# A change to a kernel

A Trainium2 kernel in raw Bass. Each change is traced through the code before it is run; then its result is given, and at the end why.

## The inputs

The reference program's inputs, by name, type and shape:

~~~text
L0_attn_a_hidden_states: float32 [8, 1024, 128]
L0_attn_a_conv_w: float32 [128, 4]
L0_attn_a_Wq: float32 [128, 64]
L0_attn_a_Wk: float32 [128, 64]
L0_attn_a_Wv: float32 [128, 128]
L0_attn_a_Wb: float32 [128, 4]
L0_attn_a_Wg: float32 [128, 128]
L0_attn_a_norm_w: float32 [32]
L0_attn_a_Wo: float32 [128, 128]
L0_attn_b_W_rkv: float32 [128, 384]
L0_attn_b_b_rkv: float32 [384]
L0_attn_b_W_o: float32 [128, 128]
L0_attn_b_b_o: float32 [128]
L0_attn_b_nu_log: float32 [128]
L0_attn_b_gamma_log: float32 [128]
L0_ffn_router_w: float32 [8, 128]
L0_ffn_w_fc: float32 [8, 128, 512]
L0_ffn_b_fc: float32 [8, 512]
L0_ffn_w_proj: float32 [8, 512, 128]
L0_ffn_b_proj: float32 [8, 128]
~~~

## The kernel

This version passes the check below. Parts that the changes do not touch are left out, as marked.

~~~python
from contextlib import ExitStack
import concourse.bass as bass
from concourse import mybir
F32 = mybir.dt.float32
F32R = mybir.dt.float32r
U32 = mybir.dt.uint32
ALU = mybir.AluOpType
ACT = mybir.ActivationFunctionType
AXX = mybir.AxisListType.X
P = 128
D = 128
HEADS = 4
DK = 16
DKP = 32
DV = 32
RH = DV + DK
C = 32
Q = P // C
SUB = 16
LN_EPS = 1e-5
RMS_EPS = 1e-5
NORM_MIN_SQ = 1e-24
E_CONST = 2.718281828459045
def bc(ap, axis, n):
    v = ap.unsqueeze(axis)
    shape = list(v.shape)
    shape[axis] = n
    return v.to_broadcast(shape)
class Chain:
    def __init__(self, eng, sem):
        self.eng, self.sem, self.base, self.k = eng, sem, 0, 0
    def mark(self, ins):
        ins.then_inc(self.sem, 1)
        self.k += 1
        return self.k
    def link(self, ins):
        self.mark(ins)
        self.wait()
    def wait(self, k=None):
        self.eng.wait_ge(self.sem, self.base + (self.k if k is None else k))
    def enter(self, i, per):
        self.done, self.per, self.k = self.base + self.k, per, 0
        self.base = i * per + self.done
    def leave(self, n):
        assert self.k == self.per, f"{self.k} links in the body, {self.per} stated"
        self.base, self.k = self.done + n * self.per, 0
def hybrid_kernel(nc, ap, out, phases=4):
    B, L, _ = ap["hidden"].shape
    NB = B * L // P
    BPB = L // P
    E, _, HID = ap["w_fc"].shape
    HC = HID // P
    GB = 4
    GT = GB * P
    NG = NB // GB
    GPB = BPB // GB
    assert GPB == 2
    NPROJ = 2 * HEADS * DK + 2 * HEADS * DV + HEADS
    KW = HEADS * DK
    KQ, V0, G0, B0 = 2 * HEADS * DK, 2 * HEADS * DK, 2 * HEADS * DK + HEADS * DV, NPROJ - HEADS
    ctx = ExitStack()
    with ctx:
        delta_ctx = ExitStack()
        def sb(name, shape, dt=F32):
            return ctx.enter_context(nc.sbuf_tensor(name, [P] + shape, dt))
        def sb1(name, shape, dt=F32):
            return delta_ctx.enter_context(nc.sbuf_tensor(name, [P] + shape, dt))
        def sem(name):
            return ctx.enter_context(nc.semaphore(name))
        ps = ctx.enter_context(nc.psum_tensor("ps", [P, 8, 512], F32))
        x = sb("x", [NB, D])
        ident = sb("ident", [P])
        bd = sb("bd", [HEADS * DV])
        m_p = sb("m_p", [C])
        neg_half = sb("neg_half", [NB])
# ... lines 76 to 80 left out
        wo = sb("wo", [D])
        normw = sb("normw", [DV])
        w_rkv = sb("w_rkv", [3 * D])
        b_rkv = sb("b_rkv", [3])
# ... lines 85 to 102 left out
        hT = sb1("hT", [L])
        kqv = sb1("kqv", [BPB, G0])
        gs = sb1("gs", [BPB, HEADS * DV])
        th = sb1("th", [BPB, HEADS])
        beta = sb1("beta", [BPB, HEADS])
# ... lines 108 to 112 left out
        R = sb1("R", [BPB, HEADS, RH])
        kqT = sb1("kqT", [BPB, 2, P])
        gp = sb1("gp", [BPB, HEADS, C])
        n_c = sb1("n_c", [BPB, HEADS, C])
        sq = n_c[:, :, :, :].rearrange("p n h j -> p n (h j)")
        n_p = sb1("n_p", [C, C])
        t_p = sb1("t_p", [C, C])
        prod = sb1("prod", [2, SUB, SUB])
        prod2 = sb1("prod2", [SUB, C])
        t_c = n_p[:, :, :].rearrange("p (n h) i -> p n h i", h=HEADS)
        t_bd = sb1("t_bd", [BPB, HEADS, P])
        p_bd = sb1("p_bd", [BPB, HEADS, P])
# ... lines 125 to 127 left out
        qp = sb1("qp", [2, KW])
        m_gs = sb1("m_gs", [BPB, HEADS * DV])
        uw = sb1("uw", [BPB, HEADS, RH])
        wk = sb1("wk", [BPB, KW])
        puw = sb1("puw", [BPB, HEADS, RH])
        qpT = sb1("qpT", [BPB, P])
        c_kn = sb1("c_kn", [BPB, KW])
        c_gs = sb1("c_gs", [BPB, HEADS * DV])
        NS = 8
        A = sb1("A", [NS, KW])
        S = sb1("S", [NS, HEADS * DV])
        o = sb1("o", [BPB, HEADS * DV])
        osq = sb1("osq", [GB, P])
        ro = sb1("ro", [2, GB * HEADS])
        oT = sb1("oT", [GT])
        def diagonal_blocks(t, i, what):
            start, dims = {
                "lm -> ml": (0, [[1, i], [C, i]]),
                "row": (i, [[C, i]]),
                "row out": (C * i, [[1, i]]),
            }[what]
            return bass.AP(tensor=t[:, :, :].tensor, offset=t[:, :, :].offset + start,
                           ap=[list(t[:, :, :].ap[0]), [SUB * C + SUB, 2]] + dims)
# ... lines 151 to 178 left out
        sel = sb("sel", [E, P], F32R)
        raw = [w[:, :, :].rearrange("p a c -> p (a c)")[:, k * L:(k + 1) * L] for w in (w_fc, w_pr)
               for k in range(E * HID // L)]
        l_yT, l_k, l_kv, l_u2, l_u1, l_r = raw[:6]
        SEMS = {}
        def s(name):
            if name not in SEMS:
                SEMS[name] = sem(name)
            return SEMS[name]
        block = ctx.enter_context(nc.Block())
        out_v = out.rearrange("b (n p) c -> p (b n) c", p=P)
        x_v = ap["hidden"].rearrange("b (n p) c -> b p n c", p=P)
        NCH = BPB * Q
        NPAIR = BPB // 2
        L_VAR, L_RSTD, L_Y, L_T, L_CONV = 1, 2, 4, 9, 32
        A_PROJ, A_NORM, A_KN, A_R, A_KQT, A_GRAM = 0, 8, 20, 22, 26, 33
        B_COPY, B_PBD, B_INV, B_TC, B_TBD, B_CKN = 16, 20, 1, 32, 33, 31
        B_APPLY, C_APPLY = ((0, 35), (1, 38)), ((2, 9), (3, 12))
        C_POST = (17, 33)
        SLOTS = C_POST[-1] + 9
        BK_O, BK_P, BK_B, BK_A = 4, 5, 6, 7
        def spread(act, ring, src, count):
            for q in range(Q):
                r = slice(C * q, C * q + C)
                ins = act.copy(ring[r, :, :, r], src[r])
            ins.then_inc(count, 1)
        N_W = 18
        @block.sync
        def _(sp):
            sp.dma_start(x[:, 0:BPB, :], x_v[0]).then_inc(s("x_in"), 16)
            kw = HEADS * DK
            vw = HEADS * DV
            loads = [
                (conv_w[:, :], ap["conv_w"]),
                (w_all[:, 0:kw], ap["Wk"]), (w_all[:, kw:2 * kw], ap["Wq"]),
                (w_all[:, V0:V0 + vw], ap["Wv"]), (w_all[:, G0:G0 + vw], ap["Wg"]),
                (w_all[:, B0:NPROJ], ap["Wb"]), (wo[:, :], ap["Wo"]),
                (normw[:, :], ap["norm_w"].partition_broadcast(P)),
                (w_rkv[:, :], ap["W_rkv"]), (b_rkv[:, :], ap["b_rkv"].rearrange("(t p) -> p t", p=P)),
                (w_o[:, :], ap["W_o"]), (bo_row[0:1, :], ap["b_o"].rearrange("(a n) -> a n", a=1)),
# ... lines 219 to 240 left out
            if phases >= 4:
                with sp.Fori(0, NG) as g:
                    sp.wait_ge(s("moe1_x"), g + 1)
                    sp.dma_start(out_v[:, bass.ds(g * GB, GB), :], x[:, bass.ds(g * GB, GB), :]).then_inc(s("stored"), 16)
            else:
                sp.wait_ge(s("phase_done"), phases)
                with sp.Fori(0, NG) as g:
# ... lines 248 to 250 left out
        def _(pool):
# ... lines 252 to 274 left out
            ch.link(pool.affine_select(out=by_head, in_=by_head, compare_op=ALU.is_ge, fill=0.0,
                                       base=0, pattern=[[-DK, HEADS], [0, DV]], channel_multiplier=1))
            ch.link(pool.affine_select(out=by_head, in_=by_head, compare_op=ALU.is_ge, fill=0.0,
                                       base=DK - 1, pattern=[[DK, HEADS], [0, DV]], channel_multiplier=-1))
            for q in range(Q):
                r = slice(C * q, C * q + C)
                ins = pool.affine_select(out=m_p[r, :], in_=m_p[r, :], compare_op=ALU.is_ge, fill=0.0,
                                         base=0, pattern=[[1, C]], channel_multiplier=-1)
            ch.link(ins)
            ch.eng.sem_inc(s("consts"), 1)
            pool.wait_ge(s("w_in"), 16 * N_W)
            pool.tensor_tensor(lam[:, 2:3], e_col[:, :], nu_col[:, :], ALU.pow)
# ... lines 287 to 292 left out
            def carry_wait(k, done, count):
                pool.wait_ge(done, count)
                pool.tensor_tensor(pool_unused[:, k:k + 1], e_col[:, :], e_col[:, :], ALU.mult)
            def stage_l(b, t):
                if t == L_RSTD:
                    pool.wait_ge(s("d_var"), b + 1)
                    pool.tensor_tensor(rstd[:, :], rstd[:, :], neg_half[:, 0:BPB], ALU.pow).then_inc(s("d_rstd"), 1)
            def stage_a(b, t):
                if t == A_NORM + 5:
                    pool.wait_ge(s("d_ss"), b + 1)
                    pool.tensor_tensor(rn[:, :, :], ss[:, :, :],
                                       neg_half[:, 0:2 * HEADS * BPB].rearrange("p (n h) -> p n h", n=BPB),
                                       ALU.pow).then_inc(s("d_rn"), 1)
            def stage_b(b, t):
                if t == 0:
                    pool.wait_ge(s("d_kqv"), (b + 1) * BPB)
                    pool.wait_ge(s("d_cgs"), b)
                    carry_wait(0, s("d_mgs"), b)
                    pool.tensor_copy(m_gs[:, :, :], gs[:, :, :]).then_inc(s("d_mgs"), 1)
                if t == B_COPY:
                    pool.wait_ge(s("d_kn"), 2 * (b + 1))
                    pool.wait_ge(s("d_ckn"), b)
                    pool.wait_ge(s("d_qp"), b * NPAIR)
                    carry_wait(3, s("d_bkq"), b)
                    pool.tensor_copy(b_kn[:, :, :].rearrange("p n (h d) -> p n h d", h=HEADS), kn[:, :, :, 0:DK])
                    pool.tensor_copy(b_qn[:, :, :].rearrange("p n (h d) -> p n h d", h=HEADS), qn[:, :, :, 0:DK])\
                        .then_inc(s("d_bkq"), 1)
                if t == B_CKN:
                    pool.wait_ge(s("d_bkq"), b + 1)
                    pool.wait_ge(s("d_prep"), b * NCH)
                    carry_wait(1, s("d_ckn"), b)
                    pool.tensor_copy(c_kn[:, :, :], b_kn[:, :, :])\
                        .then_inc(s("d_ckn"), 1)
            def stage_c(b, t):
                if t == 0:
                    pool.wait_ge(s("d_mgs"), b + 1)
                    pool.wait_ge(s("d_og"), b * GPB)
                    carry_wait(2, s("d_cgs"), b)
                    pool.tensor_copy(c_gs[:, :, :], m_gs[:, :, :]).then_inc(s("d_cgs"), 1)
                for half, t0 in enumerate(C_POST):
                    if t == t0 + 2:
                        pool.wait_ge(s("d_oss"), b * GPB + half + 1)
                        pool.tensor_tensor(ro[:, half], ro[:, half], neg_half[:, 0:GB * HEADS], ALU.pow)\
                            .then_inc(s("d_ro"), 1)
            for t in range(SLOTS):
                stage_l(0, t)
            for t in range(SLOTS):
                stage_a(0, t)
                stage_l(1, t)
            for t in range(SLOTS):
                stage_b(0, t)
                stage_a(1, t)
                stage_l(2, t)
            with pool.Fori(0, B - 3) as i:
                for t in range(SLOTS):
                    stage_c(i, t)
                    stage_b(i + 1, t)
                    stage_a(i + 2, t)
                    stage_l(i + 3, t)
# ... lines 352 to 360 left out
            def moe_pool(m):
                with pool.Fori(0, NG) as g:
                    pool.wait_ge(s(f"moe{m}_var"), g + 1)
                    pool.tensor_tensor(rstd[:, 0:GB], rstd[:, 0:GB], neg_half[:, 0:GB], ALU.pow)\
                        .then_inc(s(f"moe{m}_rstd"), 1)
# ... lines 366 to 374 left out
        def _(ve):
            ch = Chain(ve, s("ve_chain"))
            def carry_wait():
                ve.memset(unused[:, :], 0.0)
            def variances(n0, nb, var_sem):
                for j in range(nb):
                    ins = ve.bn_stats(stats[:, j, :], x[:, bass.ds(n0 + j, 1), :].rearrange("p a c -> p (a c)"))
                ch.link(ins)
                carry_wait()
                for j in range(nb):
                    ins = ve.bn_aggr(mv[:, j, :], stats[:, j, :])
                ch.link(ins)
                ve.tensor_scalar(rstd[:, 0:nb], mv[:, 0:nb, 1], LN_EPS, None, ALU.add).then_inc(s(var_sem), 1)
            def normalise(n0, nb, rstd_sem, rstd_at, y_sem):
                ve.wait_ge(s(rstd_sem), rstd_at)
                for j in range(nb):
                    ve.tensor_scalar(y[:, j, :], x[:, bass.ds(n0 + j, 1), :].rearrange("p a c -> p (a c)"),
                                     mv[:, j, 0:1], rstd[:, j:j + 1], ALU.subtract, ALU.mult).then_inc(s(y_sem), 1)
            ve.wait_ge(s("consts"), 1)
            ve.wait_ge(s("w_in"), 16 * N_W)
            LINKS_A, LINKS_B, LINKS_C = 2 + 2 * 3 + 4 + 1, 1 + 2 * (C - 1), 2 * 4
            marks = {}
            def stage_l(b, t):
                if t == L_VAR:
                    ve.wait_ge(s("x_in"), 16 * b + 16)
                    variances(b * BPB, BPB, "d_var")
                if t == L_Y:
                    normalise(b * BPB, BPB, "d_rstd", b + 1, "d_y")
                half, k = divmod(t - L_CONV, 4)
                if 0 <= half < GPB:
                    cv = hT[:, half * GT:(half + 1) * GT]
                    src = yT[:, half * GT + k:half * GT + k + GT]
                    if k == 0:
                        ve.wait_ge(s("d_yT"), b * GPB + GPB)
                        marks["conv"] = ch.mark(ve.tensor_scalar(cv, src, conv_w[:, 0:1], None, ALU.mult))
                    else:
                        ch.wait(marks["conv"])
                        ins = ve.scalar_tensor_tensor(cv, src, conv_w[:, k:k + 1], cv, ALU.mult, ALU.add)
                        if k < 3:
                            marks["conv"] = ch.mark(ins)
                        else:
                            ins.then_inc(s("d_conv"), 1)
            def stage_a(b, t):
                for half in range(GPB):
                    hb = slice(half * GB, (half + 1) * GB)
                    if t == A_NORM + half:
                        ve.wait_ge(s("d_kqv"), b * BPB + (half + 1) * GB)
                        marks["sq", half] = ch.mark(ve.tensor_tensor(sq[:, hb], kqv[:, hb, 0:KQ], kqv[:, hb, 0:KQ], ALU.mult))
                    if t == A_NORM + 2 + half:
                        ch.wait(marks["sq", half])
                        marks["ss"] = ch.mark(ve.tensor_reduce(ss[:, hb], sq[:, hb].rearrange("p n (h d) -> p n h d", d=DK),
                                                               AXX, ALU.add))
                if t == A_NORM + 4:
                    ch.wait(marks["ss"])
                    ve.tensor_scalar(ss[:, :, :], ss[:, :, :], NORM_MIN_SQ, None, ALU.max).then_inc(s("d_ss"), 1)
                for k, (dst, c0, h0) in enumerate(((kn, 0, 0), (qn, HEADS * DK, HEADS))):
                    if t == A_KN + k:
                        ve.wait_ge(s("d_rn"), b + 1)
                        ve.wait_ge(s("d_bkq"), b)
                        ve.tensor_tensor(dst[:, :, :, 0:DK],
                                         kqv[:, :, c0:c0 + HEADS * DK].rearrange("p n (h d) -> p n h d", d=DK),
                                         bc(rn[:, :, h0:h0 + HEADS], 3, DK), ALU.mult).then_inc(s("d_kn"), 1)
                if t == A_R:
                    ve.tensor_scalar(beta[:, :, :], th[:, :, :], 0.5, 0.5, ALU.mult, ALU.add)
                    marks["beta"] = ch.mark(ve.tensor_scalar(nbeta[:, :, :], th[:, :, :], -0.5, -0.5, ALU.mult, ALU.add))
                for half in range(GPB):
                    hb = slice(half * GB, (half + 1) * GB)
                    if t == A_R + 1 + half:
                        ch.wait(marks["beta"])
                        ve.wait_ge(s("d_bR"), b)
                        ve.tensor_tensor(R[:, hb, :, 0:DV],
                                         kqv[:, hb, V0:V0 + HEADS * DV].rearrange("p n (h d) -> p n h d", d=DV),
                                         bc(beta[:, hb, :], 3, DV), ALU.mult)
                if t == A_R + 3:
                    ve.wait_ge(s("d_kn"), 2 * b + 2)
                    ve.tensor_tensor(R[:, :, :, DV:RH], kn[:, :, :, 0:DK], bc(beta[:, :, :], 3, DK),
                                     ALU.mult).then_inc(s("d_R"), 1)
                n = t - A_GRAM
                if 0 <= n < BPB:
                    ve.wait_ge(s("d_gram"), b * BPB + n + 1)
                    ve.tensor_tensor(n_c[:, n], ps[:, 0:HEADS, 0:C], bc(nbeta[:, n, :], 2, C), ALU.mult)
                    if n == 0:
                        ve.wait_ge(s("d_pbd"), 2 * b)
                    ve.tensor_tensor(gp[:, n], ps[:, 0:HEADS, C:2 * C], bc(m_p[:, :], 1, HEADS),
                                     ALU.mult).then_inc(s("d_gp"), 1)
            def row_of_inverse(b, t, step):
                i = t - B_INV + 1
                if t == 0 and step == 0:
                    ve.wait_ge(s("d_gp"), (b + 1) * BPB)
                    ve.wait_ge(s("d_tbd"), 2 * b)
                    marks["row"] = ch.mark(ve.transpose(n_p[:, :, :], n_c[:, :, :, :].rearrange("p n h j -> p j (n h)")))
                if 1 <= i < C and step == 0:
                    ch.wait(marks["row"])
                    if i < SUB:
                        ins = ve.tensor_tensor(prod[:, :, 0:i, 0:i], diagonal_blocks(t_p, i, "lm -> ml"),
                                               bc(diagonal_blocks(n_p, i, "row"), 2, i), ALU.mult)
                    else:
                        t_ml = t_p[:, 0:i, 0:SUB].rearrange("p l m -> p m l")
                        n_row = n_p[:, 0:i, i:i + 1].rearrange("p l a -> p a l").to_broadcast([P, SUB, i])
                        ins = ve.tensor_tensor(prod2[:, :, 0:i], t_ml, n_row, ALU.mult)
                    marks["prod"] = ch.mark(ins)
                if 1 <= i < C and step == 1:
                    ch.wait(marks["prod"])
                    if i < SUB:
                        ins = ve.tensor_reduce(diagonal_blocks(t_p, i, "row out"), prod[:, :, 0:i, 0:i], AXX, ALU.add)
                    else:
                        ins = ve.tensor_reduce(t_p[:, i, 0:SUB], prod2[:, :, 0:i], AXX, ALU.add)
                    marks["row"] = ch.mark(ins)
            def stage_b(b, t):
                if t == B_TC:
                    ch.wait(marks["row"])
                    ve.transpose(t_c.rearrange("p n h i -> p i (n h)"), t_p[:, :, :]).then_inc(s("d_inv"), 1)
                apply(b, t, B_APPLY)
            def apply(b, t, pairs):
                for p, t0 in pairs:
                    if t == t0 + 1:
                        pair = slice(2 * p, 2 * p + 2)
                        ve.wait_ge(s("d_puw"), b * NPAIR + p + 1)
                        ve.wait_ge(s("d_qT"), b * NPAIR + p)
                        ve.wait_ge(s("d_bkq"), b + 1)
                        ve.tensor_tensor(qp[:, :, :].rearrange("p n (h d) -> p n h d", h=HEADS), b_qn[:, pair, :].rearrange("p n (h d) -> p n h d", h=HEADS),
                                         puw[:, pair, :, DV:RH], ALU.subtract).then_inc(s("d_qp"), 1)
            def states(b, t):
                if t == 0:
                    ve.memset(S[0:KW, 0, :], 0.0).then_inc(s("d_S"), 1)
                c = t - 1
                if 0 <= c < NCH - 1:
                    if c == 0:
                        ve.wait_ge(s("d_prep"), b * NCH + 1)
                    else:
                        ve.wait_ge(s("d_step"), b * (NCH - 2) + c)
                    if c + 1 >= NS:
                        ve.wait_ge(s("d_qs"), b * BPB + (c + 1 - NS) // Q + 1)
                    ve.tensor_tensor(S[0:KW, (c + 1) % NS, :], ps[0:KW, c % Q, P:2 * P], bd[0:KW, :], ALU.mult)\
                        .then_inc(s("d_S"), 1)
            def stage_c(b, t):
                apply(b, t, C_APPLY)
                for c in range(Q) if t == 0 else [t + 2] if 2 <= t and t + 2 < NCH else []:
                    ve.wait_ge(s("d_prep"), b * NCH + c + 1)
                    ve.tensor_tensor(A[0:KW, c % NS, :], ident[0:KW, 0:KW], ps[0:KW, c % Q, 0:KW], ALU.subtract)\
                        .then_inc(s("d_A"), 1)
                n, k = divmod(t - Q, Q)
                if 0 <= n < BPB and k == 0:
                    ve.wait_ge(s("d_qs"), b * BPB + n + 1)
                    ve.wait_ge(s("d_oT"), b * GPB)
                    ve.tensor_tensor(o[:, n, :].rearrange("p (h d) -> p h d", h=HEADS), puw[:, n, :, 0:DV],
                                     ps[:, BK_O, 0:P].rearrange("p (h d) -> p h d", h=HEADS), ALU.add)\
                        .then_inc(s("d_o"), 1)
                for half, t0 in enumerate(C_POST):
                    blocks = slice(half * GB, (half + 1) * GB)
                    if t == t0:
                        ve.wait_ge(s("d_o"), b * BPB + (half + 1) * GB)
                        marks["osq"] = ch.mark(ve.tensor_tensor(osq[:, :, :], o[:, blocks, :], o[:, blocks, :], ALU.mult))
                    if t == t0 + 1:
                        ch.wait(marks["osq"])
                        ch.link(ve.tensor_reduce(ro[:, half], osq[:, :, :].rearrange("p n (h d) -> p (n h) d", d=DV),
                                                 AXX, ALU.add))
                        ve.tensor_scalar(ro[:, half], ro[:, half], 1.0 / DV, RMS_EPS, ALU.mult, ALU.add)\
                            .then_inc(s("d_oss"), 1)
                    gs4 = c_gs[:, blocks, :].rearrange("p n (h d) -> p (n h) d", d=DV)
                    if t == t0 + 2:
                        ve.wait_ge(s("d_cgs"), b + 1)
                        marks["gs"] = ch.mark(ve.tensor_tensor(gs4, gs4, bc(normw[:, :], 1, GB * HEADS), ALU.mult))
                    if t == t0 + 3:
                        ch.wait(marks["gs"])
                        marks["gs"] = ch.mark(ve.tensor_tensor(c_gs[:, blocks, :], c_gs[:, blocks, :], o[:, blocks, :],
                                                               ALU.mult))
                    if t == t0 + 5:
                        ch.wait(marks["gs"])
                        ve.wait_ge(s("d_ro"), b * GPB + half + 1)
                        ve.tensor_tensor(o[:, blocks, :].rearrange("p n (h d) -> p (n h) d", d=DV), gs4,
                                         bc(ro[:, half], 2, DV), ALU.mult).then_inc(s("d_og"), 1)
                    if t == t0 + 8:
                        ve.wait_ge(s("d_out"), b * GPB + half + 1)
                        xg = x[:, bass.ds(b * BPB + half * GB, GB), :]
                        ve.tensor_tensor(xg, xg, ps[:, BK_P, :].rearrange("p (n c) -> p n c", n=GB), ALU.add)\
                            .then_inc(s("d_x"), 1)
            for t in range(SLOTS):
                stage_l(0, t)
            for t in range(SLOTS):
                stage_a(0, t)
                stage_l(1, t)
            for t in range(SLOTS):
# ... lines 558 to 562 left out
            with ve.Fori(0, B - 3) as i:
                ch.enter(i, LINKS_C + LINKS_B + LINKS_A)
                for t in range(SLOTS):
                    row_of_inverse(i + 1, t, 0)
# ... lines 567 to 589 left out
            ve.wait_ge(s("d_x"), GPB * B)
            ve.sem_inc(s("phase_done"), 1)
            def split_weights():
                ch.link(ve.tensor_tensor(sel_col[0:2 * E, :], ident[0:2 * E, 0:E], ident[0:2 * E, E:2 * E], ALU.add))
                ve.tensor_copy(sel[0:2 * E, :, :], bc(sel_col[0:2 * E, :], 2, P))
                for e in range(E):
                    ve.wait_ge(s("w_hi"), 2 * e + 1)
                    ve.tensor_tensor(wfl[:, e, :], w_fc[:, e, :], wfh[:, e, :].bitcast(F32), ALU.subtract)\
                        .then_inc(s("split"), 1)
                    k = slice(e * HC, (e + 1) * HC)
                    ve.wait_ge(s("w_hi"), 2 * e + 2)
                    ve.tensor_tensor(wpl[:, k, :], w_pr[:, k, :], wph[:, k, :].bitcast(F32), ALU.subtract)\
                        .then_inc(s("split"), 1)
            def moe_vector(m):
                def sm(name):
                    return s(f"moe{m}_{name}")
                def route(g):
# ... lines 607 to 615 left out
                    ch.link(ve.tensor_tensor(dlt[:, :], top[:, :, 1], top[:, :, 0], ALU.subtract))
                    ve.sem_inc(sm("dlt"), 1)
                    ch.link(ve.tensor_copy(idxf[:, :, 0:2], idx[:, :, 0:2]))
                    for k in range(2):
                        ins = ve.tensor_tensor(oh[:, k], bc(iota8[:, :], 1, GB), bc(idxf[:, :, k], 2, E), ALU.is_equal)
                    ch.link(ins)
                def combine(g):
                    ve.wait_ge(sm("tanh"), g + 1)
                    ve.tensor_scalar(w12[:, 0, :], tnh[:, :], -0.5, 0.5, ALU.mult, ALU.add)
                    ch.link(ve.tensor_scalar(w12[:, 1, :], tnh[:, :], 0.5, 0.5, ALU.mult, ALU.add))
                    for k in range(2):
                        ins = ve.tensor_tensor(oh[:, k], oh[:, k], bc(w12[:, k, :], 2, E), ALU.mult)
                    ch.link(ins)
                    ch.link(ve.tensor_tensor(comb[:, :, :], oh[:, 0], oh[:, 1], ALU.add))
                    ch.link(ve.tensor_copy(comb2[:, :, 0:E], comb[:, :, :]))
                    ve.tensor_tensor(comb2[:, :, E:2 * E], comb[:, :, :], comb2[:, :, 0:E].bitcast(F32), ALU.subtract)\
                        .then_inc(sm("comb"), 1)
                LINKS_ROUTE, LINKS_LN, LINKS_HID = 9, 2, E
                def tokens_low(g, p):
                    ve.wait_ge(sm("yh"), g + 1)
                    ve.tensor_tensor(yTl[:, p, :], yTf[:, :], yTh[:, p, :].bitcast(F32), ALU.subtract).then_inc(sm("yl"), 1)
                def hidden_low(g, e, c):
                    ve.wait_ge(sm("hid"), g * E * HC + e * HC + c + 1 + HC)
                    ve.wait_ge(sm("pr"), g * E + e + 1)
                    if c == HC - 1:
                        ch.link(ve.tensor_copy(hidh[:, e % 2, c, :], hidf[:, c, :]))
                    ve.tensor_tensor(hidl[:, e % 2, c, :], hidf[:, c, :], hidh[:, e % 2, c, :].bitcast(F32),
                                     ALU.subtract).then_inc(sm("lo"), 1)
                def weigh(g, e):
                    ve.wait_ge(sm("pr"), g * E + e + 3)
                    ve.wait_ge(sm("wb"), g * E + e + 1)
                    if e == 0:
                        ve.wait_ge(sm("flush"), g)
                    else:
                        ve.wait_ge(sm("acc"), g * (E - 1) + max(e - 1, 0))
                    ve.tensor_tensor(acc[:, :] if e == 0 else scaled[:, :], ps[:, 6, :], wb[:, e % 2, :], ALU.mult)\
                        .then_inc(sm("mul"), 1)
                def gather(g, e):
                    ve.wait_ge(sm("mul"), g * E + e + 1)
                    ve.wait_ge(sm("acc"), g * (E - 1) + e - 1)
                    ve.tensor_tensor(acc[:, :], acc[:, :], scaled[:, :], ALU.add).then_inc(sm("acc"), 1)
                def residual(g):
                    ve.wait_ge(sm("flush"), g + 1)
                    xg = x[:, bass.ds(g * GB, GB), :]
                    ve.tensor_tensor(xg, xg, ps[:, 0, :].rearrange("p (n c) -> p n c", n=GB), ALU.add)\
                        .then_inc(sm("x"), 1)
                def group(g, p, first=False, last=False):
# ... lines 663 to 665 left out
                    for e in range(E):
                        step = (g, e + 1) if e + 1 < E else (g + 1, 0)
                        ahead = e + 1 < E or not last
                        if ahead:
# ... lines 670 to 709 left out
                ve.wait_ge(sm("x"), NG)
                ve.sem_inc(s("phase_done"), 1)
            if phases >= 2:
                moe_vector(0)
            if phases >= 3:
                kk, kv, u1, u2, rr = l_k, l_kv, l_u1, l_u2, l_r
                with ve.Fori(0, B) as b:
# ... lines 717 to 719 left out
                    for half in range(GPB):
                        ve.wait_ge(s("l_k"), b * GPB + half + 1)
                        hs = slice(half * GT, half * GT + GT)
                        ins = ve.scalar_tensor_tensor(kv[:, hs], ps[:, 4 + 3 * half, :], b_rkv[:, 2:3], kk[:, hs],
                                                      ALU.add, ALU.mult)
# ... lines 725 to 741 left out
                ve.wait_ge(s("l_x"), GPB * B)
                ve.sem_inc(s("phase_done"), 1)
            if phases >= 4:
                moe_vector(1)
        @block.scalar
        def _(act):
# ... lines 748 to 750 left out
            def stage_l(b, t):
                for half in range(GPB):
                    if t == L_T + half:
                        act.wait_ge(s("d_T"), b * GPB + half + 1)
                        act.copy(yT[:, 3 + half * GT:3 + (half + 1) * GT], ps[:, BK_A, :]).then_inc(s("d_yT"), 1)
                    if t == L_CONV + 4 * half + 4:
                        act.wait_ge(s("d_conv"), b * GPB + half + 1)
                        h = hT[:, half * GT:(half + 1) * GT]
                        act.activation(h, h, ACT.Silu).then_inc(s("d_h"), 1)
            def stage_a(b, t):
                n = t - A_PROJ
                if 0 <= n < BPB:
                    act.wait_ge(s("d_proj"), b * BPB + n + 1)
                    if n == 0:
                        act.wait_ge(s("d_R"), b)
                        act.wait_ge(s("d_mgs"), b)
                    bank = (BK_A, BK_B)[n % 2]
                    act.copy(kqv[:, n, :], ps[:, bank, 0:G0])
                    act.activation(th[:, n, :], ps[:, bank, B0:NPROJ], ACT.Tanh, scale=0.5)
                    act.activation(gs[:, n, :], ps[:, bank, G0:B0], ACT.Silu).then_inc(s("d_kqv"), 1)
                p = t - A_KQT
                if 0 <= p < NPAIR:
                    act.wait_ge(s("d_kqT"), b * NPAIR + p + 1)
                    act.copy(kqT[:, 2 * p:2 * p + 2], ps[:, BK_A, :].rearrange("p (n z t) -> p n z t", n=2, z=2))\
                        .then_inc(s("d_kqTs"), 1)
            def stage_b(b, t):
                if t == B_COPY:
                    act.wait_ge(s("d_R"), b + 1)
                    act.wait_ge(s("d_y1"), b * NPAIR)
                    act.copy(b_R[:, :, :, :], R[:, :, :, :]).then_inc(s("d_bR"), 1)
                for half in range(GPB):
                    blocks = slice(half * GB, (half + 1) * GB)
                    if t == B_PBD + half:
                        act.wait_ge(s("d_gp"), (b + 1) * BPB)
                        act.wait_ge(s("d_pp"), b * NPAIR)
                        spread(act, p_bd[:, blocks], gp[:, blocks], s("d_pbd"))
                    if t == B_TBD:
                        act.wait_ge(s("d_inv"), b + 1)
                        act.wait_ge(s("d_y1"), b * NPAIR)
                        spread(act, t_bd[:, blocks], t_c[:, blocks], s("d_tbd"))
                apply(b, t, B_APPLY)
            def apply(b, t, pairs):
                for p, t0 in pairs:
                    pair = slice(2 * p, 2 * p + 2)
                    b_ps = ps[:, BK_B, 0:2 * HEADS * RH].rearrange("p (n h d) -> p n h d", n=2, h=HEADS)
                    taken = b if p >= 2 else b - 1
                    some = 0 if p >= 2 else 2 * (p + 1)
                    later = not (type(b) is int and taken < 0)
                    if t == t0:
                        act.wait_ge(s("d_y1"), b * NPAIR + p + 1)
                        if later:
                            act.wait_ge(s("d_prep"), taken * NCH + some * Q)
                        act.copy(wk[:, pair, :].rearrange("p n (h d) -> p n h d", h=HEADS), b_ps[:, :, :, DV:RH])
                        act.copy(uw[:, pair], b_ps).then_inc(s("d_uw"), 1)
                    if t == t0 + 1:
                        act.wait_ge(s("d_pp"), b * NPAIR + p + 1)
                        if later:
                            act.wait_ge(s("d_o"), taken * BPB + some)
                        act.copy(puw[:, pair], b_ps).then_inc(s("d_puw"), 1)
                    if t == t0 + 2:
                        act.wait_ge(s("d_qT"), b * NPAIR + p + 1)
                        if later:
                            act.wait_ge(s("d_qs"), taken * BPB + some)
                        act.copy(qpT[0:KW, 2 * p, :], ps[0:KW, BK_B, 0:P])
                        act.copy(qpT[0:KW, 2 * p + 1, :], ps[KW:2 * KW, BK_B, 0:P]).then_inc(s("d_qTs"), 1)
            def stage_c(b, t):
                apply(b, t, C_APPLY)
                for half, t0 in enumerate(C_POST):
                    if t == t0 + 6:
                        act.wait_ge(s("d_oT"), b * GPB + half + 1)
                        act.copy(oT[:, :], ps[:, BK_P, :]).then_inc(s("d_oTs"), 1)
            for t in range(SLOTS):
                stage_l(0, t)
            for t in range(SLOTS):
                stage_a(0, t)
                stage_l(1, t)
            for t in range(SLOTS):
                stage_b(0, t)
                stage_a(1, t)
                stage_l(2, t)
            with act.Fori(0, B - 3) as i:
                for t in range(SLOTS):
                    stage_c(i, t)
                    stage_b(i + 1, t)
                    stage_a(i + 2, t)
                    stage_l(i + 3, t)
            for t in range(SLOTS):
# ... lines 838 to 845 left out
            def moe_scalar(m):
                def sm(name):
                    return s(f"moe{m}_{name}")
                def tokens(g):
                    act.wait_ge(sm("T"), g + 1)
                    act.copy(yTf[:, :], ps[:, 0, :]).then_inc(sm("yf"), 1)
                def tokens_high(g, p):
                    act.wait_ge(sm("yf"), g + 1)
                    act.copy(yTh[:, p, :], yTf[:, :]).then_inc(sm("yh"), 1)
                def weights(g):
                    act.wait_ge(sm("cT"), g + 1)
                    act.copy(combT[0:2 * E, :], ps[0:2 * E, 1, :]).then_inc(sm("cTs"), 1)
                def order(g):
                    act.wait_ge(sm("dlt"), g + 1)
                    act.activation(tnh[:, :], dlt[:, :], ACT.Tanh, scale=0.5).then_inc(sm("tanh"), 1)
                def group(g, p, first=False, last=False):
# ... lines 862 to 881 left out
                    if not last:
                        weights(g + 1)
                act.sem_inc(sm("hid"), HC)
                act.sem_inc(sm("lo"), HC)
                act.sem_inc(sm("pr"), 2)
                if m == 0:
                    for e in range(E):
                        act.wait_ge(s("fc_in"), 16 * e + 16)
                        act.copy(wfh[:, e, :], w_fc[:, e, :]).then_inc(s("w_hi"), 1)
                        k = slice(e * HC, (e + 1) * HC)
                        act.wait_ge(s("pr_in"), 16 * e + 16)
                        act.copy(wph[:, k, :], w_pr[:, k, :]).then_inc(s("w_hi"), 1)
# ... lines 894 to 905 left out
            if phases >= 3:
                kk, rr = l_k, l_r
                act.sem_inc(s("l_xT"), 1)
                with act.Fori(0, B) as b:
                    for half in range(GPB):
# ... lines 911 to 913 left out
                    for half in range(GPB):
                        hs = slice(half * GT, half * GT + GT)
                        act.wait_ge(s("l_rkv"), b * GPB + half + 1)
                        act.activation(rr[:, hs], ps[:, 2 + 3 * half, :], ACT.Tanh, bias=half_br[:, :], scale=0.5)
# ... lines 918 to 921 left out
        def _(pe):
# ... lines 923 to 928 left out
            def stage_l(b, t):
                half = t - L_T
                if 0 <= half < GPB:
                    for j in range(GB):
                        pe.wait_ge(s("d_y"), b * BPB + half * GB + j + 1)
                        pe.wait_ge(s("d_yT"), b * GPB + half)
                        pe.wait_ge(s("d_kqv"), b * BPB)
                        ins = pe.transpose(ps[:, BK_A, j * P:(j + 1) * P], y[:, half * GB + j, :], ident[:, :])
                    ins.then_inc(s("d_T"), 1)
            def stage_a(b, t):
                n = t - A_PROJ
                if 0 <= n < BPB:
                    pe.wait_ge(s("d_h"), b * GPB + n // GB + 1)
                    bank = (BK_A, BK_B)[n % 2]
                    if n >= 2:
                        pe.wait_ge(s("d_kqv"), b * BPB + n - 1)
                    if n == 1 and not (type(b) is int and b < 2):
                        pe.wait_ge(s("d_qTs"), (b - 2) * NPAIR + 2)
                    pe.matmul(ps[:, bank, 0:NPROJ], hT[:, n * P:(n + 1) * P], w_all[:, :],
                              start=True, stop=True).then_inc(s("d_proj"), 1)
                p = t - A_KQT
                if 0 <= p < NPAIR:
                    pe.wait_ge(s("d_kn"), 2 * b + 2)
                    pe.wait_ge(s("d_kqTs"), b * NPAIR + p)
                    pe.wait_ge(s("d_yT"), (min(b + 2, B) if type(b) is int else b + 2) * GPB)
                    for j in range(2):
                        for z, v in enumerate((kn, qn)):
                            ins = pe.transpose(ps[:, BK_A, (2 * j + z) * P:(2 * j + z + 1) * P],
                                               v[:, 2 * p + j].rearrange("p h d -> p (h d)"), ident[:, :])
                    ins.then_inc(s("d_kqT"), 1)
                n = t - A_GRAM
                if 0 <= n < BPB:
                    pe.wait_ge(s("d_kqTs"), (b + 1) * NPAIR)
                    pe.wait_ge(s("d_gp"), b * BPB + n)
                    for h in range(HEADS):
                        rows = slice(DKP * h, DKP * h + DKP)
                        for q in range(Q):
                            r = slice(C * q, C * q + C)
                            m = slice(0, 2 * C) if q == 0 and h == 0 else r
                            ins = pe.matmul(ps[m, h, 0:2 * C], kqT[rows, n, 0, m], kqT[rows, n, :, r],
                                            start=True, stop=True)
                    ins.then_inc(s("d_gram"), 1)
            def stage_b(b, t):
                apply(b, t, B_APPLY)
            def apply(b, t, pairs):
                for p, t0 in pairs:
                    def heads(mat, rhs, done):
                        for j in range(2):
                            for h in range(HEADS):
                                k = (j * HEADS + h) * RH
                                ins = pe.matmul(ps[:, BK_B, k:k + RH], mat[:, 2 * p + j, h, :], rhs[:, 2 * p + j, h, :],
                                                start=True, stop=True)
                        ins.then_inc(done, 1)
                    if t == t0:
                        pe.wait_ge(s("d_bR"), b + 1)
                        pe.wait_ge(s("d_tbd"), 2 * b + p // 2 + 1)
                        pe.wait_ge(s("d_qTs"), b * NPAIR + p)
                        if p == 2:
                            pe.wait_ge(s("d_kqv"), (min(b + 3, B) if type(b) is int else b + 3) * BPB)
                        heads(t_bd, b_R, s("d_y1"))
                    if t == t0 + 1:
                        pe.wait_ge(s("d_pbd"), 2 * b + p // 2 + 1)
                        pe.wait_ge(s("d_uw"), b * NPAIR + p + 1)
                        heads(p_bd, uw, s("d_pp"))
                    if t == t0 + 2:
                        pe.wait_ge(s("d_qp"), b * NPAIR + p + 1)
                        pe.transpose(ps[:, BK_B, 0:P], qp[:, :, :].rearrange("p n c -> p (n c)"), ident[:, :])\
                            .then_inc(s("d_qT"), 1)
            def stage_c(b, t):
                apply(b, t, C_APPLY)
                def prepare(c):
                    n, q = divmod(c, Q)
                    r = slice(C * q, C * q + C)
                    if c % (2 * Q) == 0:
                        pe.wait_ge(s("d_uw"), b * NPAIR + n // 2 + 1)
                    pe.matmul(ps[0:KW, q, 0:KW], wk[r, n, :], c_kn[r, n, :],
                              start=True, stop=True, skip_group_check=True)
                    pe.matmul(ps[0:KW, q, P:2 * P], c_kn[r, n, :], uw[r, n, :, 0:DV],
                              start=False, stop=True, skip_group_check=True).then_inc(s("d_prep"), 1)
                if t == 0:
                    pe.wait_ge(s("d_gp"), min(b + 2, B) * BPB if type(b) is int else (b + 2) * BPB)
                    pe.wait_ge(s("d_ckn"), b + 1)
                    for c in range(Q):
                        prepare(c)
                c = t - 1
                if 1 <= c < NCH - 1:
                    pe.wait_ge(s("d_A"), b * NCH + c + 1)
                    pe.wait_ge(s("d_S"), b * NCH + c + 1)
                    pe.matmul(ps[0:KW, c % Q, P:2 * P], A[:, c % NS, :], S[:, c % NS, :],
                              start=False, stop=True, skip_group_check=True).then_inc(s("d_step"), 1)
                    if c + 3 < NCH:
                        prepare(c + 3)
                n, k = divmod(t - Q, Q)
                if 0 <= n < BPB and k == 0:
                    pe.wait_ge(s("d_S"), b * NCH + Q * n + Q)
                    pe.wait_ge(s("d_qTs"), b * NPAIR + n // 2 + 1)
                    pe.wait_ge(s("d_o"), b * BPB + n)
                    for q in range(Q):
                        r = slice(C * q, C * q + C)
                        ins = pe.matmul(ps[r, BK_O, 0:P], qpT[:, n, r], S[:, (Q * n + q) % NS, :],
                                        start=True, stop=True, skip_group_check=True)
                    ins.then_inc(s("d_qs"), 1)
                for half, t0 in enumerate(C_POST):
                    if t == t0 + 6:
                        pe.wait_ge(s("d_og"), b * GPB + half + 1)
                        pe.wait_ge(s("d_x"), b * GPB + half)
                        for j in range(GB):
                            ins = pe.transpose(ps[:, BK_P, j * P:(j + 1) * P], o[:, half * GB + j, :], ident[:, :])
                        ins.then_inc(s("d_oT"), 1)
                    if t == t0 + 7:
                        pe.wait_ge(s("d_oTs"), b * GPB + half + 1)
                        for j in range(GB):
                            ins = pe.matmul(ps[:, BK_P, j * P:(j + 1) * P], oT[:, j * P:(j + 1) * P], wo[:, :],
                                            start=True, stop=True)
                        ins.then_inc(s("d_out"), 1)
# ... lines 1044 to 1068 left out
                def sm(name):
                    return s(f"moe{m}_{name}")
                def turn(g):
                    for j in range(GB):
                        pe.wait_ge(sm("y"), g * GB + j + 1)
                        ins = pe.transpose(ps[:, 0, j * P:(j + 1) * P], y[:, j, :], ident[:, :])
                    ins.then_inc(sm("T"), 1)
                def logits(g):
                    pe.wait_ge(sm("yf"), g + 1)
                    for j in range(GB):
                        ins = pe.matmul(ps[:, 1, j * E:(j + 1) * E], yTf[:, j * P:(j + 1) * P], routerT[:, :],
                                        start=True, stop=True)
                    ins.then_inc(sm("lg"), 1)
                def turn_weights(g):
                    pe.wait_ge(sm("comb"), g + 1)
                    for j in range(GB):
                        ins = pe.transpose(ps[0:2 * E, 1, j * P:(j + 1) * P], comb2[:, j, :].bitcast(F32), ident[:, :])
                    ins.then_inc(sm("cT"), 1)
                def up(g, e, p):
                    if e == 0:
                        pe.wait_ge(sm("yl"), g + 1)
                    if m == 0:
                        pe.wait_ge(s("split"), 2 * e + 1)
                    for c in range(HC):
                        pe.wait_ge(sm("hid"), g * E * HC + e * HC + c + 1)
                        cols = slice(c * P, (c + 1) * P)
                        pe.matmul(ps[:, 2 + c, :], wfh[:, e, cols], yTh[:, p, :], start=True, stop=False)
                        pe.matmul(ps[:, 2 + c, :], wfh[:, e, cols], yTl[:, p, :], start=False, stop=False)
                        pe.matmul(ps[:, 2 + c, :], wfl[:, e, cols], yTh[:, p, :], start=False, stop=True)\
                            .then_inc(sm("fc"), 1)
                def weight(g, e):
                    if e == 0:
                        pe.wait_ge(sm("cTs"), g + 1)
                    pe.wait_ge(sm("wb"), g * E + e)
                    pe.matmul(ps[:, 7, :], sel[0:2 * E, e, :], combT[0:2 * E, :], start=True, stop=True)\
                        .then_inc(sm("w"), 1)
                def down(g, e):
                    if m == 0:
                        pe.wait_ge(s("split"), 2 * e + 2)
                    pe.wait_ge(sm("mul"), g * E + e)
                    for c in range(HC):
                        pe.wait_ge(sm("lo"), g * E * HC + e * HC + c + 1 + HC)
                        k = e * HC + c
                        pe.matmul(ps[:, 6, :], wph[:, k, :], hidh[:, e % 2, c, :], start=(c == 0), stop=False)
                        pe.matmul(ps[:, 6, :], wph[:, k, :], hidl[:, e % 2, c, :], start=False, stop=False)
                        ins = pe.matmul(ps[:, 6, :], wpl[:, k, :], hidh[:, e % 2, c, :], start=False, stop=(c == HC - 1))
                    ins.then_inc(sm("pr"), 1)
                def bias(g, last):
                    if last:
                        pe.wait_ge(sm("x"), g)
                    else:
                        pe.wait_ge(sm("yf"), g + 2)
                    for j in range(GB):
                        pe.matmul(ps[:, 0, j * D:(j + 1) * D], combT[0:2 * E, j * P:(j + 1) * P].bitcast(F32),
                                  b_pr2[0:2 * E, :], start=(j == 0), stop=False, skip_group_check=True)
                def flush(g):
                    pe.wait_ge(sm("acc"), (g + 1) * (E - 1))
                    for j in range(GB):
                        ins = pe.matmul(ps[:, 0, j * D:(j + 1) * D], acc[:, j * P:(j + 1) * P], ident[:, :],
                                        start=False, stop=True, skip_group_check=True)
                    ins.then_inc(sm("flush"), 1)
# ... lines 1130 to 1186 left out
_NAMES = {
# ... lines 1188 to 1194 left out
PHASES = 4
def kernel(**inputs):
# ... lines 1197 to 1201 left out
    for short, name in _NAMES.items():
        a = np.ascontiguousarray(inputs[name])
        arrays[f"in_{short}"] = a
        aps[short] = nc.dram_tensor(f"in_{short}", a.shape, F32, kind="ExternalInput").ap()
    out = nc.dram_tensor("out_x", inputs[_NAMES["hidden"]].shape, F32, kind="ExternalOutput").ap()
# ... lines 1207 to 1210 left out
~~~

## The check

Each version is built for the chip and then run in the instruction-level simulator with its race detector on. The run must end, and the outputs must be finite and agree with the reference within bounds. A version can fail by a data race, a semaphore race, a deadlock, NaN or inf, wrong values, a read of memory that it has not written, or a refusal by the build. The simulator fills memory that was never written with NaN and refuses most reads of bytes that still belong to an earlier tile. The race detector takes semaphore waits and drains, with what follows from them, as order. Queue order serves between TensorE's matmuls and transposes, except in the row-tile case below; on another engine it does not order a compute instruction's write after an earlier compute instruction's read, whatever the distance. It also counts as data races, when nothing orders them, two engines on one PSUM bank and 32-partition quadrant, reads included; two matmuls from different row tiles of one tiling mode into one bank and quadrant; and two Pool instructions in which different Q7 cores both read or both write the same 16 partitions, the cores being counted from each operand's start partition. A wait on an engine's compute instruction covers its earlier compute instructions. Most reads of SBUF or PSUM bytes last written under another tensor's name are refused, padding included.

## Change 1, to the kernel above

~~~diff
--- before.py
+++ after.py
@@ -194,7 +194,7 @@
         A_PROJ, A_NORM, A_KN, A_R, A_KQT, A_GRAM = 0, 8, 20, 22, 26, 33
         B_COPY, B_PBD, B_INV, B_TC, B_TBD, B_CKN = 16, 20, 1, 32, 33, 31
         B_APPLY, C_APPLY = ((0, 35), (1, 38)), ((2, 9), (3, 12))
-        C_POST = (17, 33)
+        C_NORMW, C_POST = (5, 24), (17, 33)
         SLOTS = C_POST[-1] + 9
         BK_O, BK_P, BK_B, BK_A = 4, 5, 6, 7
         def spread(act, ring, src, count):
@@ -330,6 +330,10 @@
                     carry_wait(2, s("d_cgs"), b)
                     pool.tensor_copy(c_gs[:, :, :], m_gs[:, :, :]).then_inc(s("d_cgs"), 1)
                 for half, t0 in enumerate(C_POST):
+                    if t == C_NORMW[half]:
+                        gs4 = c_gs[:, half * GB:(half + 1) * GB, :].rearrange("p n (h d) -> p (n h) d", d=DV)
+                        pool.wait_ge(s("d_cgs"), b + 1)
+                        pool.tensor_tensor(gs4, gs4, bc(normw[:, :], 1, GB * HEADS), ALU.mult).then_inc(s("d_gw"), 1)
                     if t == t0 + 2:
                         pool.wait_ge(s("d_oss"), b * GPB + half + 1)
                         pool.tensor_tensor(ro[:, half], ro[:, half], neg_half[:, 0:GB * HEADS], ALU.pow)\
@@ -392,7 +396,7 @@
                                      mv[:, j, 0:1], rstd[:, j:j + 1], ALU.subtract, ALU.mult).then_inc(s(y_sem), 1)
             ve.wait_ge(s("consts"), 1)
             ve.wait_ge(s("w_in"), 16 * N_W)
-            LINKS_A, LINKS_B, LINKS_C = 2 + 2 * 3 + 4 + 1, 1 + 2 * (C - 1), 2 * 4
+            LINKS_A, LINKS_B, LINKS_C = 2 + 2 * 3 + 2 + 1, 2 * (C - 1), 2 * 2
             marks = {}
             def stage_l(b, t):
                 if t == L_VAR:
@@ -417,11 +421,8 @@
             def stage_a(b, t):
                 for half in range(GPB):
                     hb = slice(half * GB, (half + 1) * GB)
-                    if t == A_NORM + half:
-                        ve.wait_ge(s("d_kqv"), b * BPB + (half + 1) * GB)
-                        marks["sq", half] = ch.mark(ve.tensor_tensor(sq[:, hb], kqv[:, hb, 0:KQ], kqv[:, hb, 0:KQ], ALU.mult))
                     if t == A_NORM + 2 + half:
-                        ch.wait(marks["sq", half])
+                        ve.wait_ge(s("d_sq"), b * GPB + half + 1)
                         marks["ss"] = ch.mark(ve.tensor_reduce(ss[:, hb], sq[:, hb].rearrange("p n (h d) -> p n h d", d=DK),
                                                                AXX, ALU.add))
                 if t == A_NORM + 4:
@@ -462,9 +463,12 @@
                 if t == 0 and step == 0:
                     ve.wait_ge(s("d_gp"), (b + 1) * BPB)
                     ve.wait_ge(s("d_tbd"), 2 * b)
-                    marks["row"] = ch.mark(ve.transpose(n_p[:, :, :], n_c[:, :, :, :].rearrange("p n h j -> p j (n h)")))
+                    ve.transpose(n_p[:, :, :], n_c[:, :, :, :].rearrange("p n h j -> p j (n h)")).then_inc(s("d_np"), 1)
                 if 1 <= i < C and step == 0:
-                    ch.wait(marks["row"])
+                    if i == 1:
+                        ve.wait_ge(s("d_np"), b + 1)
+                    else:
+                        ch.wait(marks["row"])
                     if i < SUB:
                         ins = ve.tensor_tensor(prod[:, :, 0:i, 0:i], diagonal_blocks(t_p, i, "lm -> ml"),
                                                bc(diagonal_blocks(n_p, i, "row"), 2, i), ALU.mult)
@@ -522,21 +526,15 @@
                         .then_inc(s("d_o"), 1)
                 for half, t0 in enumerate(C_POST):
                     blocks = slice(half * GB, (half + 1) * GB)
-                    if t == t0:
-                        ve.wait_ge(s("d_o"), b * BPB + (half + 1) * GB)
-                        marks["osq"] = ch.mark(ve.tensor_tensor(osq[:, :, :], o[:, blocks, :], o[:, blocks, :], ALU.mult))
                     if t == t0 + 1:
-                        ch.wait(marks["osq"])
+                        ve.wait_ge(s("d_osq"), b * GPB + half + 1)
                         ch.link(ve.tensor_reduce(ro[:, half], osq[:, :, :].rearrange("p n (h d) -> p (n h) d", d=DV),
                                                  AXX, ALU.add))
                         ve.tensor_scalar(ro[:, half], ro[:, half], 1.0 / DV, RMS_EPS, ALU.mult, ALU.add)\
                             .then_inc(s("d_oss"), 1)
                     gs4 = c_gs[:, blocks, :].rearrange("p n (h d) -> p (n h) d", d=DV)
-                    if t == t0 + 2:
-                        ve.wait_ge(s("d_cgs"), b + 1)
-                        marks["gs"] = ch.mark(ve.tensor_tensor(gs4, gs4, bc(normw[:, :], 1, GB * HEADS), ALU.mult))
                     if t == t0 + 3:
-                        ch.wait(marks["gs"])
+                        ve.wait_ge(s("d_gw"), b * GPB + half + 1)
                         marks["gs"] = ch.mark(ve.tensor_tensor(c_gs[:, blocks, :], c_gs[:, blocks, :], o[:, blocks, :],
                                                                ALU.mult))
                     if t == t0 + 5:
@@ -768,6 +766,13 @@
                     act.copy(kqv[:, n, :], ps[:, bank, 0:G0])
                     act.activation(th[:, n, :], ps[:, bank, B0:NPROJ], ACT.Tanh, scale=0.5)
                     act.activation(gs[:, n, :], ps[:, bank, G0:B0], ACT.Silu).then_inc(s("d_kqv"), 1)
+                half = t - (A_NORM + 1)
+                if 0 <= half < GPB:
+                    hb = slice(half * GB, (half + 1) * GB)
+                    act.wait_ge(s("d_kqv"), b * BPB + (half + 1) * GB)
+                    if half == 0:
+                        act.wait_ge(s("d_np"), b)
+                    act.activation(sq[:, hb], kqv[:, hb, 0:KQ], ACT.Square).then_inc(s("d_sq"), 1)
                 p = t - A_KQT
                 if 0 <= p < NPAIR:
                     act.wait_ge(s("d_kqT"), b * NPAIR + p + 1)
@@ -816,6 +821,10 @@
             def stage_c(b, t):
                 apply(b, t, C_APPLY)
                 for half, t0 in enumerate(C_POST):
+                    if t == t0:
+                        act.wait_ge(s("d_o"), b * BPB + (half + 1) * GB)
+                        act.wait_ge(s("d_oss"), b * GPB + half)
+                        act.activation(osq[:, :, :], o[:, half * GB:(half + 1) * GB, :], ACT.Square).then_inc(s("d_osq"), 1)
                     if t == t0 + 6:
                         act.wait_ge(s("d_oT"), b * GPB + half + 1)
                         act.copy(oT[:, :], ps[:, BK_P, :]).then_inc(s("d_oTs"), 1)
~~~

### Trace

1. Hunks in order.
   - Constants: `C_NORMW = (5, 24)` added.
   - Pool `stage_c`: in-place `c_gs *= normw` at slots 5 and 24, incrementing `d_gw`.
   - Link counts: A 13→11, B 63→62, C 8→4.
   - DVE `stage_a`: square removed; the reduce waits on `d_sq`.
   - `row_of_inverse`: the `n_p` transpose increments `d_np`; row 1 waits on it.
   - DVE `stage_c`: `osq` square, `normw` product and their waits on `d_o` and `d_cgs` removed; waits on `d_osq` and `d_gw` added.
   - ACT `stage_a`: `Square` of `kqv` into `sq` (a view of `n_c`) at slots 9 and 10.
   - ACT `stage_c`: `Square` of `o` into `osq` at slots 17 and 33.

2. Chain counts. `stage_l` links `bn_stats` and `bn_aggr` (2) and marks conv for k=0,1,2 in two halves (6). `stage_a` marks `ss` twice and `beta` once (3). That gives 11, as stated. Rows 1..31 mark `prod` and `row`, giving 62. `stage_c` has one link and one `gs` mark per half, giving 4. The body total is 77, so the assertion in `leave` agrees. With `B_INV = 1`, i equals t. At i=1 the wait is on `d_np`, and `marks["row"]` is first set at i=1 step 1, before i=2 uses it.

3. Does ACT overwrite `n_c` while the transpose still reads it? In body i, `stage_a(i+2)` runs at t=9 and waits `d_np >= i+2`. The transposes of batches 0..i+1 give exactly i+2, the last at DVE slot 0 of `row_of_inverse(i+1)`. That transpose first waited `d_gp >= (i+2)*8`, so the earlier `n_c` writes are complete too. For batch 0 the wait is 0, and nothing earlier used the buffer. Half 1 comes behind half 0's wait on the same queue. The old `ss` reductions of `sq` lie before that transpose on DVE, so their reads are covered as well.

4. The other direction: DVE writes `n_c[:, n]` at slots 33..40 of the same batch. The reductions waited `d_sq >= 2b+1` and `2b+2`, and `ch.wait(marks["ss"])` at slot 12 completes their reads. ACT writes and DVE reads both precede the gram products. No gap remains.

5. `kqv` for ACT's `Square`. It is written by `act.copy` on the same engine, and queue order alone would not make the data visible. The wait `d_kqv >= 8b+4` (then 8b+8) is on the third activation of each block, which covers the copy. At t=9 all eight blocks were issued by t=7, so the self-wait is reachable. The next overwrite at n=0 of batch b+1 waits `d_R >= b+1`. DVE reached that increment only after its `d_sq` waits, so ACT's reads are ordered before ACT's later write.

6. DVE lost its own `d_kqv` wait. It still reads `kqv` at slots 20, 21, 23 and 24 and `th` at 22. `d_sq = 2b+2`, awaited at slot 11, is incremented by an ACT instruction later than all eight blocks' copies and Tanhs. This is a stronger ordering than before.

7. Row 1 of the inverse. The removed `ch.wait(marks["row"])` also completed older DVE accesses: the `t_p` read by the `t_c` transpose, the last `prod` and `prod2` reads, and the `n_c` read. The `d_np` wait is on a transpose later than all of them, so the new writes of `prod` and `t_p` stay ordered. `n_p` and `t_c` share bytes; the unchanged `d_tbd >= 2b` wait precedes the transpose and protects ACT's spread.

8. `osq`, with t0=17. Blocks n=0..3 of `o` are written at slots 4, 8, 12 and 16, and ACT waits `d_o >= 8b+4`. For half 1, n=7 falls at slot 32 and ACT waits 8b+8 at 33. For reuse, half 1 waits `d_oss >= 2b+1`, and half 0 of the next batch waits 2b+2. Each `d_oss` increment follows `ch.link` on the reduction that reads `osq`. Both the old read and the old write are closed.

9. Does DVE still see its own `o` at t0+3 with the `d_o` wait gone? It awaits `d_osq` at t0+1; ACT's instruction waited for `d_o`, so the order follows transitively. The write of `o` at t0+5 comes after DVE has awaited `d_osq`, which finished ACT's read, and after `marks["gs"]`, which finished DVE's own read.

10. The removed `osq` mark also protected `ro`. The reduction at slot 18 of batch b overwrites `ro[:, 0]`, last read by DVE at slot 22 of batch b-1. The chain `d_osq` ← `d_o >= 8b+4` ends on a slot-16 DVE instruction of batch b, later than that read. For half 1, the slot-38 read of batch b-1 lies before the slot-32 write of `o`. Pool's `pow` was already awaited through `d_ro`. Closed.

11. Pool's product. `c_gs` is filled by Pool's copy at slot 0, and `d_cgs >= b+1` is awaited before the in-place product. `normw` arrives under the `w_in >= 16*N_W` wait already taken by Pool. All operands start at partition 0, so each Q7 core keeps its own 16 partitions. All are in SBUF, which matters because the Trainium skill's GPSIMD engine reference excludes PSUM operands. The dtype is fp32 and the shapes are [P,16,32] with a zero step on `normw`, the same shapes as DVE used.

12. Could Pool's slot-24 product meet DVE's `c_gs` work at slots 20 and 22? DVE uses blocks 0..3, Pool blocks 4..7. Half 1 on DVE at slot 36 waits `d_gw >= 2b+2`; half 0 at slot 20 waits 2b+1. The next copy into `c_gs` waits `d_og >= 2(b+1)`, reached after those waits, so Pool's own older writes are also ordered.

13. Deadlock check. ACT at slot 9 needs only DVE's slot 0 beyond its older needs. DVE at slot 10 runs `apply` for p=2, needing `d_puw` from ACT slot 10; ACT issues `stage_c` before `stage_a` in a slot, and its slot-11 need `d_qT` comes after both squares. DVE slots 10 and 11 need squares of ACT slots 9 and 10. ACT slot 17 needs DVE slot 16, and DVE slot 18 needs ACT slot 17. ACT slot 33 needs DVE slot 32, whose `d_qs` needs the `d_S` value 8·4 from DVE slot 31. Pool's new waits are on its own slot-0 copy. Every edge points to an earlier or equal slot. The DVE body and the tail loops of DVE, ACT and Pool are partly left out; their call order is not guessed at.

14. Legality and values. ACT computes `Square` on fp32 SBUF operands with default bias, as `Silu` already does. The Trainium skill's "ScalarE: Activation LUTs" lists `Square` with a 1 ULP budget, so the norms barely change. That page warns about a function missing from the active table set, and says the compiler back end normally places the load. `sq[:, hb]` and `kqv[:, hb, 0:128]` are both [P,4,128]. Four more semaphores are used; the total cannot be formed from the printed lines. No tensor is added.

15. Weighing. No fault was found. The riskiest new access is ACT's write of `sq` over `n_c`, closed by `act.wait_ge(s("d_np"), b)` together with the transpose's own increment. Next is the loss of DVE's wait on `d_o`, closed through `d_osq`. What remains uncertain is the unprinted tail loops and the semaphore total. The forecast is a pass.

Verdict before the run: it passes the check (chance of passing: 90 in 100).

### Result

The version passed the check.

## Why change 1 passed

A near version failed with a data race:

~~~text
RaceCondition: Single-core race (core 0)
WRITE(n_c) without proper synchronization with prior op READ(n_c) which is DVE instruction #95, but this WRITE is only synchronized with DVE instructions through #94.
Prior Instruction I-532 : DVE StreamTranspose wait:S[d_tbd]>=0 out=[dt.float32@n_p_set:[[1024, 128], [1, 1024]]] in=[dt.float32@n_c_set:[[1024, 128], [1, 32], [32, 32]]]  update:S[ve_chain]++1
Current Instruction I-5427 : ACT Activation wait:S[d_np]>=1 out=[dt.float32@n_c_set:[[1024, 128], [1, 512]]] in=[dt.float32@kqv_set:[[2048, 128], [256, 4], [1, 128]], 0, 1, 0] func=ActivationFunctionType.Square  update:S[d_sq]++1
~~~

From that version to this one:

~~~diff
--- before.py
+++ after.py
@@ -397,5 +397,5 @@
             ve.wait_ge(s("consts"), 1)
             ve.wait_ge(s("w_in"), 16 * N_W)
-            LINKS_A, LINKS_B, LINKS_C = 2 + 2 * 3 + 2 + 1, 1 + 2 * (C - 1), 2 * 2
+            LINKS_A, LINKS_B, LINKS_C = 2 + 2 * 3 + 2 + 1, 2 * (C - 1), 2 * 2
             marks = {}
             def stage_l(b, t):
@@ -464,8 +464,10 @@
                     ve.wait_ge(s("d_gp"), (b + 1) * BPB)
                     ve.wait_ge(s("d_tbd"), 2 * b)
-                    marks["row"] = ch.mark(ve.transpose(n_p[:, :, :], n_c[:, :, :, :].rearrange("p n h j -> p j (n h)")))
-                    ve.sem_inc(s("d_np"), 1)
+                    ve.transpose(n_p[:, :, :], n_c[:, :, :, :].rearrange("p n h j -> p j (n h)")).then_inc(s("d_np"), 1)
                 if 1 <= i < C and step == 0:
-                    ch.wait(marks["row"])
+                    if i == 1:
+                        ve.wait_ge(s("d_np"), b + 1)
+                    else:
+                        ch.wait(marks["row"])
                     if i < SUB:
                         ins = ve.tensor_tensor(prod[:, :, 0:i, 0:i], diagonal_blocks(t_p, i, "lm -> ml"),
~~~

The easiest place to break is ACT's new `act.activation(sq[:, hb], kqv[:, hb, 0:KQ], ACT.Square)`. Its output `sq` is a view of `n_c`, which DVE's `ve.transpose(n_p[:, :, :], n_c...)` reads for the previous batch. ACT waits `act.wait_ge(s("d_np"), b)`, and that protects only if the increment means that the transpose has completed. Here it does, because `.then_inc(s("d_np"), 1)` sits on the transpose itself.

The near version marked the transpose on `ve_chain` and then issued `ve.sem_inc(s("d_np"), 1)`. Its `ch.wait(marks["row"])` came only after that increment. The message shows this: I-532, DVE #95, updates `ve_chain`. I-5427 waits `S[d_np]>=1` and writes `n_c`, yet is ordered only through DVE #94.

The deciding rule is in the Trainium skill's PSUM page: a semaphore instruction runs on the sequencer, which waits only for earlier instructions to be dispatched, so the increment belongs on the producing instruction. The message agrees.

The link count falls from 63 to 62, since the transpose is no longer a chain mark. Row 1 waits `d_np >= b + 1` instead, which covers the transpose and the DVE work before it. Body i then holds 11 + 62 + 4 = 77 links. ACT's square in `stage_a(i + 2)` waits for i + 2, the count after the transpose of batch i + 1.

The trace in hindsight. The forecast was right. Step 3 decided it, with step 15 naming the transpose's own increment; step 7 covers row 1. Step 3 never says why the increment rides on the transpose and does not follow it in a bare `sem_inc`, with no wait or explicit drain between, which is the point the near version shows. The pass settles, for the simulator, the doubts of steps 13 to 15 about the left-out DVE body and tail loops and about the semaphore total. Steps 13 and 14 rested partly on those left-out lines. Behaviour on a chip: not run.

To carry over. When work moves to another engine and its output reuses a buffer, check that the semaphore it waits on is incremented by the last reader itself or by a later compute instruction of its engine, or after a wait for that reader or an explicit drain, and not by a bare `sem_inc` issued behind it.
